# A change to a kernel

A Trainium2 kernel in raw Bass. Each change is traced through the code before it is run; then its result is given, and at the end why.

## The inputs

From the reference program:

~~~python
kernel_name = 'mk_adj_resnorm_d1_adj_512_bc9177'
_drawn_inputs = setup_inputs
def setup_inputs(seed: int = 0):
    np.random.seed(seed)
    _w = jnp.asarray
    def _rec_inputs():
        import jax
        import jax.numpy as jnp
        _gk = jax.random.key(seed)
        x = 7.22e-05 + 1 * jax.random.normal(jax.random.fold_in(_gk, 1), (16, 1024, 512), jnp.float32)
        _w = (1.0 + jnp.arange(1024, dtype=jnp.float32)) ** -0.5
        _w = _w / _w.mean()
        _pij = jnp.clip(0.00390625 * _w[:, None] * _w[None, :], 0.0, 1.0)
        _a = jax.random.uniform(jax.random.fold_in(_gk, 2), (16, 1024, 1024)) < _pij
        adj = _a.astype(jnp.int32)
        return x, adj
    x, adj = _rec_inputs()
    def _L0_gnn_setup():
        import jax, jax.numpy as jnp
        import numpy as np
        EMBED_DIM = 512
        N_HEADS = 8
        HEAD_DIM = EMBED_DIM // N_HEADS
        NEG_INF = -1000000000.0
        key = jax.random.key(seed)
        ks = jax.random.split(key, 10)
        bs, n_agents = (64, 256)
        inputs = jax.random.normal(ks[0], (bs, n_agents, EMBED_DIM), dtype=jnp.float32)
        adj = jax.random.randint(ks[1], (bs, n_agents, n_agents), 0, 2, dtype=jnp.int32)
        s = 1.0 / np.sqrt(EMBED_DIM)
        Wq = jax.random.normal(ks[2], (EMBED_DIM, EMBED_DIM), dtype=jnp.float32) * s
        Wk = jax.random.normal(ks[3], (EMBED_DIM, EMBED_DIM), dtype=jnp.float32) * s
        Wv = jax.random.normal(ks[4], (EMBED_DIM, EMBED_DIM), dtype=jnp.float32) * s
        Wo = jax.random.normal(ks[5], (EMBED_DIM, EMBED_DIM), dtype=jnp.float32) * s
        bq = jnp.zeros((EMBED_DIM,), jnp.float32)
        bk = jnp.zeros((EMBED_DIM,), jnp.float32)
        bv = jnp.zeros((EMBED_DIM,), jnp.float32)
        bo = jnp.zeros((EMBED_DIM,), jnp.float32)
        return {'inputs': inputs, 'adj': adj, 'Wq': Wq, 'bq': bq, 'Wk': Wk, 'bk': bk, 'Wv': Wv, 'bv': bv, 'Wo': Wo, 'bo': bo}
    _L0_gnn_all = _L0_gnn_setup()
    _L0_gnn_in = {k: v for k, v in _L0_gnn_all.items() if k in ('Wq', 'bq', 'Wk', 'bk', 'Wv', 'bv', 'Wo', 'bo', )}
    del _L0_gnn_all
    return {
        "x": x,
        "adj": adj,
        "L0_gnn_Wq": _L0_gnn_in["Wq"],
        "L0_gnn_bq": _L0_gnn_in["bq"],
        "L0_gnn_Wk": _L0_gnn_in["Wk"],
        "L0_gnn_bk": _L0_gnn_in["bk"],
        "L0_gnn_Wv": _L0_gnn_in["Wv"],
        "L0_gnn_bv": _L0_gnn_in["bv"],
        "L0_gnn_Wo": _L0_gnn_in["Wo"],
        "L0_gnn_bo": _L0_gnn_in["bo"],
    }
def setup_inputs(seed=0):
    import zlib
    import numpy as np
    out = dict(_drawn_inputs(seed))
    spreads = {'L0_gnn_bq': (0.0, 0.348),
     'L0_gnn_bk': (0.0, 0.8),
     'L0_gnn_bv': (0.0, 0.1),
     'L0_gnn_bo': (0.0, 0.1)}
    factors = {}
    for name, (base, spread) in spreads.items():
        noise = np.random.default_rng([zlib.crc32(name.encode()), seed]).standard_normal(out[name].shape)
        drawn = base * np.exp(spread * noise) if base else spread * noise
        out[name] = jnp.asarray(drawn.astype(out[name].dtype))
    for name, factor in factors.items():
        out[name] = (out[name] * factor).astype(out[name].dtype)
    return out
~~~

## The kernel

This version passes the check below.

~~~python
import concourse.bass as bass
from concourse import mybir
from contextlib import ExitStack
F32 = mybir.dt.float32
F32R = mybir.dt.float32r
BF16 = mybir.dt.bfloat16
I32 = mybir.dt.int32
ALU = mybir.AluOpType
ACT = mybir.ActivationFunctionType
P = 128
BATCH, N, D = 16, 1024, 512
HEADS = 8
HD = D // HEADS
PAIRS = HEADS // 2
KD = D // P
QT = N // P
HALF = 512
SCALE = HD ** -0.5
MASKED = -1e30
LN_EPS = 1e-5
def until(engine, sem, r, per, count):
    if not isinstance(r, int):
        engine.wait_ge(sem, r * per + count)
    elif r * per + count > 0:
        engine.wait_ge(sem, r * per + count)
def project(nc, x, wq, bq, wk, bk, wv, bv, qk_all, v_all):
    XT_ITEMS, QK_ITEMS, V_ITEMS = QT, 2 * PAIRS * 2, QT
    ITEMS = XT_ITEMS + QK_ITEMS + V_ITEMS
    BANKS = 8
    with ExitStack() as ctx:
        def sb(name, shape, dt):
            return ctx.enter_context(nc.sbuf_tensor(name, shape, dt))
        def sem(name):
            return ctx.enter_context(nc.semaphore(name))
        w_raw = sb("w_raw", [P, 3, KD, D], F32)
        w_hi = sb("w_hi", [P, 3, KD, D], F32R)
        w_lo = sb("w_lo", [P, 3, KD, D], F32R)
        bias_qk = sb("bias_qk", [P, 2, PAIRS], F32)
        bias_v = sb("bias_v", [P, D], F32)
        ident = sb("ident", [P, P], F32)
        x_in = sb("x_in", [P, QT, D], F32)
        xt_hi = sb("xt_hi", [P, KD, N], F32R)
        xt_lo = sb("xt_lo", [P, KD, N], F32R)
        out_qk = sb("out_qk", [P, 2, N], F32)
        out_v = sb("out_v", [P, 2, D], F32)
        bank = [ctx.enter_context(nc.psum_tensor(f"bank{n}", [P, HALF], F32)) for n in range(BANKS)]
        w_in = [sem(f"w_in{n}") for n in range(3)]
        bias_in = sem("bias_in")
        w_hi_done = sem("w_hi_done")
        w_lo_done = sem("w_lo_done")
        ident_zero = sem("ident_zero")
        ident_done = sem("ident_done")
        first_x = [sem(f"first_x{n}") for n in range(2)]
        x_loaded = sem("x_loaded")
        filled = sem("filled")
        hi_done = sem("hi_done")
        emptied = sem("emptied")
        qk_free = [sem(f"qk_free{n}") for n in range(2)]
        v_free = [sem(f"v_free{n}") for n in range(2)]
        block = ctx.enter_context(nc.Block())
        @block.gpsimd
        def _(pool):
            nc.gpsimd.memset(ident[:, :], 0.0).then_inc(ident_zero, 1)
            pool.wait_ge(ident_zero, 1)
            nc.gpsimd.affine_select(out=ident[:, :], in_=ident[:, :], compare_op=ALU.not_equal, fill=1.0,
                                    base=0, pattern=[[-1, P]], channel_multiplier=1).then_inc(ident_done, 1)
            with pool.Fori(1, BATCH) as b:
                pool.wait_ge(filled, b * ITEMS - (ITEMS - XT_ITEMS))
                pool.dma_start(x_in[:, :, :],
                               x[bass.ds(b, 1), :, :].rearrange("o (t p) d -> p (o t) d", p=P)).then_inc(x_loaded, 16)
        @block.sync
        def _(sp):
            def load_first_x(half):
                rows, tiles = slice(half * HALF, (half + 1) * HALF), slice(half * QT // 2, (half + 1) * QT // 2)
                sp.dma_start(x_in[:, tiles, :], x[0, rows, :].rearrange("(t p) d -> p t d", p=P)
                             ).then_inc(first_x[half], 16)
            load_first_x(0)
            for n, w in enumerate((wq, wk, wv)):
                sp.dma_start(w_raw[:, n, :, :], w.rearrange("(k p) n -> p k n", p=P)).then_inc(w_in[n], 16)
                if n == 0:
                    load_first_x(1)
            with nc.allow_non_contiguous_dma(reason="512 bias values, once"):
                for n, v in enumerate((bq, bk)):
                    sp.dma_start(bias_qk[:, n, :], v.rearrange("(g p) -> p g", p=P)).then_inc(bias_in, 16)
            sp.dma_start(bias_v[:, :], bv.rearrange("(a n) -> a n", a=1).to_broadcast([P, D])).then_inc(bias_in, 16)
            with sp.Fori(0, BATCH) as b:
                for g in range(2 * PAIRS):
                    which, pair = g // PAIRS, g % PAIRS
                    sp.wait_ge(emptied, b * ITEMS + (XT_ITEMS + 2 * g + 2))
                    sp.dma_start(qk_all[bass.ds(b, 1), which, pair * P:(pair + 1) * P, :]
                                 .rearrange("o p n -> p (o n)"),
                                 out_qk[:, g % 2, :]).then_inc(qk_free[g % 2], 16)
                for t in range(V_ITEMS):
                    sp.wait_ge(emptied, b * ITEMS + (XT_ITEMS + QK_ITEMS + t + 1))
                    sp.dma_start(v_all[bass.ds(b, 1), t * P:(t + 1) * P, :].rearrange("o p n -> p (o n)"),
                                 out_v[:, t % 2, :]).then_inc(v_free[t % 2], 16)
            for n in range(2):
                sp.wait_ge(qk_free[n], 16 + BATCH * PAIRS * 16)
                sp.wait_ge(v_free[n], 16 + BATCH * V_ITEMS // 2 * 16)
        @block.tensor
        def _(pe):
            pe.wait_ge(ident_done, 1)
            def product(out, parts):
                terms = [(a, b, k) for a, b in ((0, 0), (0, 1), (1, 0)) for k in range(KD)]
                for n, (a, b, k) in enumerate(terms):
                    lhs, rhs = parts(a, b, k)
                    last = nc.tensor.matmul(out, lhs, rhs, start=n == 0, stop=n == len(terms) - 1)
                last.then_inc(filled, 1)
            xt, w = (xt_hi, xt_lo), (w_hi, w_lo)
            def batch(b):
                if not isinstance(b, int):
                    pe.wait_ge(x_loaded, b * 16)
                for t in range(XT_ITEMS):
                    if isinstance(b, int) and t % (XT_ITEMS // 2) == 0:
                        pe.wait_ge(first_x[t // (XT_ITEMS // 2)], 16)
                    until(pe, emptied, b, ITEMS, t - BANKS + 1)
                    for k in range(KD):
                        last = nc.tensor.transpose(bank[t][:, k * P:(k + 1) * P], x_in[:, t, k * P:(k + 1) * P],
                                                   ident[:, :])
                    last.then_inc(filled, 1)
                for n in range(QK_ITEMS):
                    item = XT_ITEMS + n
                    which, pair, half = n // (2 * PAIRS), n // 2 % PAIRS, n % 2
                    if n % (2 * PAIRS) == 0:
                        pe.wait_ge(w_lo_done, which + 1)
                    until(pe, emptied, b, ITEMS, max(item - BANKS + 1, (half + 1) * XT_ITEMS // 2))
                    product(bank[item % BANKS][:, :],
                            lambda i, j, k: (w[i][:, which, k, pair * P:(pair + 1) * P],
                                             xt[j][:, k, half * HALF:(half + 1) * HALF]))
                pe.wait_ge(w_lo_done, 3)
                for t in range(V_ITEMS):
                    item = XT_ITEMS + QK_ITEMS + t
                    until(pe, emptied, b, ITEMS, item - BANKS + 1)
                    product(bank[item % BANKS][:, :],
                            lambda i, j, k: (xt[i][:, k, t * P:(t + 1) * P], w[j][:, 2, k, :]))
            batch(0)
            with pe.Fori(1, BATCH) as b:
                batch(b)
        @block.scalar
        def _(act):
            def split_weight(n):
                act.wait_ge(w_in[n], 16)
                nc.scalar.activation(w_hi[:, n, :, :], w_raw[:, n, :, :], ACT.Copy).then_inc(w_hi_done, 1)
            def batch(b):
                for t in range(XT_ITEMS):
                    if isinstance(b, int) and t == XT_ITEMS // 2:
                        split_weight(0)
                    until(act, filled, b, ITEMS, t + 1)
                    nc.scalar.activation(xt_hi[:, :, t * P:(t + 1) * P],
                                         bank[t][:, :].rearrange("p (k n) -> p k n", k=KD),
                                         ACT.Copy).then_inc(hi_done, 1)
                if isinstance(b, int):
                    split_weight(1)
                    split_weight(2)
            batch(0)
            with act.Fori(1, BATCH) as b:
                batch(b)
        @block.vector
        def _(dve):
            for n in range(2):
                dve.nop().then_inc(qk_free[n], 16)
                dve.nop().then_inc(v_free[n], 16)
            def split_weight(n):
                dve.wait_ge(w_hi_done, n + 1)
                nc.vector.tensor_tensor(w_lo[:, n, :, :], w_raw[:, n, :, :], w_hi[:, n, :, :].bitcast(F32),
                                        ALU.subtract).then_inc(w_lo_done, 1)
            def batch(b):
                for t in range(XT_ITEMS):
                    if isinstance(b, int) and t == XT_ITEMS // 2:
                        split_weight(0)
                    until(dve, hi_done, b, XT_ITEMS, t + 1)
                    nc.vector.tensor_tensor(xt_lo[:, :, t * P:(t + 1) * P],
                                            bank[t][:, :].rearrange("p (k n) -> p k n", k=KD),
                                            xt_hi[:, :, t * P:(t + 1) * P].bitcast(F32),
                                            ALU.subtract).then_inc(emptied, 1)
                if isinstance(b, int):
                    split_weight(1)
                    split_weight(2)
                    dve.wait_ge(bias_in, 48)
                for n in range(QK_ITEMS):
                    item = XT_ITEMS + n
                    g, half = n // 2, n % 2
                    which, pair = g // PAIRS, g % PAIRS
                    if half == 0:
                        until(dve, qk_free[g % 2], b, PAIRS * 16, (g // 2 + 1) * 16)
                    until(dve, filled, b, ITEMS, item + 1)
                    nc.vector.tensor_scalar(out_qk[:, g % 2, half * HALF:(half + 1) * HALF],
                                            bank[item % BANKS][:, :], bias_qk[:, which, pair:pair + 1], None,
                                            ALU.add).then_inc(emptied, 1)
                for t in range(V_ITEMS):
                    item = XT_ITEMS + QK_ITEMS + t
                    until(dve, v_free[t % 2], b, V_ITEMS // 2 * 16, (t // 2 + 1) * 16)
                    until(dve, filled, b, ITEMS, item + 1)
                    nc.vector.tensor_tensor(out_v[:, t % 2, :], bank[item % BANKS][:, :], bias_v[:, :],
                                            ALU.add).then_inc(emptied, 1)
            batch(0)
            with dve.Fori(1, BATCH) as b:
                batch(b)
def attend(nc, x, adj, wo, bo, qk_all, v_all, out):
    ROUND = 2
    ROUNDS = BATCH // ROUND
    FIRST, LAST = 0, ROUNDS - 1
    BT = HEADS * QT
    TILES = ROUND * BT
    UNIT = 4
    PARTS = 2
    UNITS = TILES // UNIT
    BU = BT // UNIT
    ALL_HEADS = ROUND * HEADS
    ALL_PAIRS = ROUND * PAIRS
    MASKS = ROUND * QT
    OUTS = ROUND * QT
    AHEAD = 3
    TAIL = 16
    CH = UNIT // 2 * P
    WO_SLOTS = (16, 24)
    RING = 4
    LOAD_HEAD, K_HI, K_LO, Q_HI, Q_LO = -12, -9, -7, -7, -5
    def out_slot(o):
        return (o // QT + 1) * BT + 11 * (o % QT) // 8
    def mask_slot(n):
        return (n // QT - 1) * BT + 4 + 4 * (n % QT)
    def outs_of(r, t, shift=0):
        return [o for o in range(-OUTS if r is not FIRST else 0, OUTS)
                if out_slot(o) + shift == t]
    def masks_of(r, t, shift=0):
        return [n for n in range(QT, MASKS + QT if r is not LAST else MASKS) if mask_slot(n) + shift == t]
    def rounds(engine, slot):
        for t in range(-AHEAD, TILES):
            slot(FIRST, t)
        with engine.Fori(1, LAST) as r:
            for t in range(TILES):
                slot(r, t)
        for t in range(TILES + TAIL):
            slot(LAST, t)
    def head_at(r, t, step):
        h = (t - step) // QT
        return h if (t - step) % QT == 0 and not (r is FIRST and h < 1) and there(r, h, ALL_HEADS) else None
    def there(r, n, per):
        return not (r is FIRST and n < 0) and not (r is LAST and n >= per)
    with ExitStack() as ctx:
        def sb(name, shape, dt):
            return ctx.enter_context(nc.sbuf_tensor(name, shape, dt))
        def pb(name, shape, dt):
            return ctx.enter_context(nc.psum_tensor(name, shape, dt))
        def sem(name):
            return ctx.enter_context(nc.semaphore(name))
        wo_hi = sb("wo_hi", [P, 2, PAIRS, D], F32R)
        wo_lo = sb("wo_lo", [P, 2, PAIRS, D], F32R)
        bias_o = sb("bias_o", [P, D], F32)
        ident = sb("ident2", [P, P], F32)
        q_stack = sb("q_stack", [P, 2, N], F32R)
        k_hi = sb("k_hi", [P, 2, N], F32R)
        k_lo = sb("k_lo", [P, 2, N], F32R)
        q_raw = sb("q_raw", [P, N], F32)
        k_raw = sb("k_raw", [P, N], F32)
        v_pair = sb("v_pair", [P, 2, QT, P], F32)
        adj_in = sb("adj_in", [P, 2, N], I32)
        mask = sb("mask", [P, ROUND, QT, N], BF16)
        prob = sb("prob", [P, RING, N], F32)
        neg_max = sb("neg_max", [P, RING], F32)
        row_sum = sb("row_sum", [P, RING], F32)
        row_inv = sb("row_inv", [P, RING], F32)
        prob_t = sb("prob_t", [P, 2, QT, 2, CH], F32)
        att_hi = sb("att_hi", [P, PAIRS, 2, 2, CH], F32R)
        att_lo = sb("att_lo", [P, PAIRS, 2, 2, CH], F32R)
        x_res = sb("x_res", [P, 2, D], F32)
        z = sb("z", [P, RING, D], F32)
        wo_raw = z
        stats = sb("stats", [P, 6], F32)
        mean_var = sb("mean_var", [P, RING, 2], F32)
        half_power = sb("half_power", [P, 1], F32)
        var_eps = sb("var_eps", [P, 1], F32)
        neg_mean = sb("neg_mean", [P, 1], F32)
        inv_std = sb("inv_std", [P, 1], F32)
        score = [pb(f"score{n}", [P, N], F32) for n in range(2)]
        turned = [pb(f"turned{n}", [P, HALF], F32) for n in range(2)]
        mixed = pb("mixed", [P, HALF], F32)
        outp = pb("outp", [P, HALF], F32)
        wo_in = sem("wo_in")
        bias_in = sem("bias_o_in")
        wo_hi_done = sem("wo_hi_done")
        wo_lo_done = sem("wo_lo_done")
        ident_zero = sem("ident2_zero")
        ident_done = sem("ident2_done")
        k_in = sem("k_in")
        q_in = sem("q_in")
        k_hi_done = sem("k_hi_done")
        q_hi_done = sem("q_hi_done")
        head_split = sem("head_split")
        v_in = [sem(f"v_in{n}") for n in range(2)]
        adj_in_done = [sem(f"adj_in_done{n}") for n in range(2)]
        x_in = [sem(f"x_in{n}") for n in range(2)]
        edges_made = sem("edges_made")
        masks_made = sem("masks_made")
        scored = sem("scored")
        masked = sem("masked")
        exped = sem("exped")
        inverted = sem("inverted")
        normed = sem("normed")
        transposed = sem("transposed")
        kept = [sem("kept_low"), sem("kept_high")]
        mixed_done = sem("mixed_done")
        att_hi_done = sem("att_hi_done")
        att_done = sem("att_done")
        projected = sem("projected")
        biased = sem("biased")
        summed = sem("summed")
        stat_done = sem("stat_done")
        ready = sem("ready")
        var_done = sem("var_done")
        std_done = sem("std_done")
        finished = sem("finished")
        z_free = [sem(f"z_free{n}") for n in range(RING)]
        block = ctx.enter_context(nc.Block())
        def batch_rows(t, r, n):
            b = r * ROUND + n // QT
            where = slice(b, b + 1) if isinstance(b, int) else bass.ds(b, 1)
            q = n % QT
            return t[where, q * P:(q + 1) * P, :].rearrange("o p n -> p (o n)")
        @block.sync
        def _(sp):
            def load_wo(n):
                if n:
                    sp.wait_ge(wo_lo_done, n)
                for h in range(2):
                    sp.dma_start(wo_raw[h * HD:(h + 1) * HD, :, :],
                                 wo.rearrange("(g two p) n -> two p g n", two=2, p=HD)[(h + n) % 2, :, :, :]
                                 ).then_inc(wo_in, 16)
            def load_head(r, h):
                until(sp, head_split, r, 2 * ALL_HEADS, 2 * h)
                sp.nop(nofuse=True)
                b, rows = r * ROUND + h // HEADS, slice(h % HEADS * HD, (h % HEADS + 1) * HD)
                where = slice(b, b + 1) if isinstance(b, int) else bass.ds(b, 1)
                for dst, which, done in ((k_raw, 1, k_in), (q_raw, 0, q_in)):
                    for n in range(2):
                        sp.dma_start(dst[n * HD:(n + 1) * HD, :],
                                     qk_all[where, which, rows, :].rearrange("o p n -> p (o n)")).then_inc(done, 16)
            def load_v(r, pair):
                until(sp, mixed_done, r, UNITS, (pair - 1) * 4)
                sp.nop(nofuse=True)
                b, cols = r * ROUND + pair // PAIRS, slice(pair % PAIRS * P, (pair % PAIRS + 1) * P)
                where = slice(b, b + 1) if isinstance(b, int) else bass.ds(b, 1)
                sp.dma_start(v_pair[:, pair % 2, :, :],
                             v_all[where, :, cols].rearrange("o (t p) d -> p (o t) d", p=P)
                             ).then_inc(v_in[pair % 2], 16)
            def load_adj(r, n):
                until(sp, masks_made, r, MASKS, n - 1)
                sp.nop(nofuse=True)
                sp.dma_start(adj_in[:, n % 2, :], batch_rows(adj, r, n)).then_inc(adj_in_done[n % 2], 16)
            def load_x(r, o):
                until(sp, summed, r, OUTS, o - 1)
                sp.nop(nofuse=True)
                sp.dma_start(x_res[:, o % 2, :], batch_rows(x, r, o)).then_inc(x_in[o % 2], 16)
            def store(r, o):
                until(sp, finished, r, OUTS, o + 1)
                sp.nop(nofuse=True)
                sp.dma_start(batch_rows(out, r, o), z[:, o % RING, :]).then_inc(z_free[o % RING], 16)
            load_head(FIRST, 0)
            for n in range(2):
                load_adj(FIRST, n)
            load_v(FIRST, 0)
            load_wo(0)
            load_head(FIRST, 1)
            for n in range(2, QT):
                load_adj(FIRST, n)
            def slot(r, t):
                h, pair = (t - LOAD_HEAD) // QT, (t - UNIT) // (2 * QT) + 1
                if r is FIRST and t == WO_SLOTS[1] - 4:
                    load_wo(1)
                    sp.dma_start(bias_o[:, :],
                                 bo.rearrange("(a n) -> a n", a=1).to_broadcast([P, D])).then_inc(bias_in, 16)
                if (t - LOAD_HEAD) % QT == 0 and h > 1 and there(r, h, ALL_HEADS):
                    load_head(r, h)
                if (t - UNIT) % (2 * QT) == 0 and there(r, pair, ALL_PAIRS):
                    load_v(r, pair)
                for n in masks_of(r, t, -3):
                    load_adj(r, n)
                for o in outs_of(r, t, -3):
                    load_x(r, o)
                for o in outs_of(r, t, 3):
                    store(r, o)
            rounds(sp, slot)
            for n in range(RING):
                sp.wait_ge(z_free[n], 16 + ROUNDS * OUTS // RING * 16)
        @block.gpsimd
        def _(pool):
            nc.gpsimd.memset(ident[:, :], 0.0).then_inc(ident_zero, 1)
            pool.wait_ge(ident_zero, 1)
            nc.gpsimd.affine_select(out=ident[:, :], in_=ident[:, :], compare_op=ALU.not_equal, fill=1.0,
                                    base=0, pattern=[[-1, P]], channel_multiplier=1).then_inc(ident_done, 1)
            nc.gpsimd.memset(half_power[:, :], -0.5).then_inc(ident_done, 1)
            def make_mask(r, n):
                until(pool, adj_in_done[n % 2], r, MASKS // 2 * 16, (n // 2 + 1) * 16)
                until(pool, masked, r, TILES, (n // QT - 1) * BT)
                pool.nop(nofuse=True)
                where = mask[:, n // QT % 2, n % QT, :]
                nc.gpsimd.tensor_scalar(where, adj_in[:, n % 2, :], 1.0, 0.0, ALU.min, ALU.max).then_inc(edges_made, 1)
                until(pool, edges_made, r, MASKS, n + 1 - QT)
                pool.nop(nofuse=True)
                nc.gpsimd.tensor_scalar(where, where, -MASKED, MASKED, ALU.mult, ALU.add).then_inc(masks_made, 1)
            def normalise(r, t):
                until(pool, inverted, r, TILES, t + 1)
                pool.nop(nofuse=True)
                nc.gpsimd.tensor_scalar(prob[:, t % RING, :], prob[:, t % RING, :],
                                        row_inv[:, t % RING:t % RING + 1], 1.0,
                                        ALU.mult, ALU.mult).then_inc(normed, 1)
            def finish(r, o):
                until(pool, ready, r, OUTS, o + 1)
                until(pool, finished, r, OUTS, o)
                pool.nop(nofuse=True)
                nc.gpsimd.tensor_scalar(var_eps[:, :], mean_var[:, o % RING, 1:2], LN_EPS, None,
                                        ALU.add).then_inc(var_done, 1)
                nc.gpsimd.tensor_scalar(neg_mean[:, :], mean_var[:, o % RING, 0:1], -1.0, None,
                                        ALU.mult).then_inc(var_done, 1)
                until(pool, var_done, r, 2 * OUTS, 2 * (o + 1))
                nc.gpsimd.tensor_tensor(inv_std[:, :], var_eps[:, :], half_power[:, :], ALU.pow).then_inc(std_done, 1)
                until(pool, std_done, r, OUTS, o + 1)
                pool.nop(nofuse=True)
                nc.gpsimd.tensor_scalar(z[:, o % RING, :], z[:, o % RING, :], neg_mean[:, :], inv_std[:, :],
                                        ALU.add, ALU.mult).then_inc(finished, 1)
            pool.wait_ge(ident_done, 2)
            def slot(r, t):
                for o in outs_of(r, t, 1):
                    finish(r, o)
                if there(r, t + AHEAD - 1, TILES):
                    normalise(r, t + AHEAD - 1)
                for n in masks_of(r, t):
                    make_mask(r, n)
            rounds(pool, slot)
        @block.tensor
        def _(pe):
            pe.wait_ge(ident_done, 2)
            def scores(r, t):
                h, q = t // QT, t % QT
                buf = h % 2
                if q == 0:
                    until(pe, head_split, r, 2 * ALL_HEADS, 2 * (h + 1))
                until(pe, masked, r, TILES, t - 1)
                for n, k in enumerate((k_hi, k_lo)):
                    for half in range(2):
                        cols = slice(half * HALF, (half + 1) * HALF)
                        last = nc.tensor.matmul(score[t % 2][:, cols], q_stack[:, buf, q * P:(q + 1) * P],
                                                k[:, buf, cols], start=n == 0, stop=n == 1)
                last.then_inc(scored, 1)
            def turn(r, t):
                until(pe, normed, r, TILES, t + 1)
                for half in range(2):
                    until(pe, kept[half], r, TILES, t)
                    for n in range(4):
                        k = half * 4 + n
                        last = nc.tensor.transpose(turned[half][:, n * P:(n + 1) * P],
                                                   prob[:, t % RING, k * P:(k + 1) * P], ident[:, :])
                    last.then_inc(transposed, 1)
            def mix(r, u, part):
                h = u * UNIT // QT
                pair = h // 2
                if part == 0:
                    if u % 4 == 0:
                        until(pe, v_in[pair % 2], r, ALL_PAIRS // 2 * 16, (pair // 2 + 1) * 16)
                    for half in range(2):
                        until(pe, kept[half], r, TILES, (u + 1) * UNIT)
                    until(pe, att_done, r, UNITS, u)
                for k in range(QT // PARTS * part, QT // PARTS * (part + 1)):
                    for n in range(2):
                        chunk = n if h % 2 == 0 else 1 - n
                        last = nc.tensor.matmul(mixed[n * HD:(n + 1) * HD, 0:CH],
                                                v_pair[:, pair % 2, k, h % 2 * HD:(h % 2 + 1) * HD],
                                                prob_t[:, u % 2, k, chunk, :], start=k == 0, stop=k == QT - 1)
                if part == PARTS - 1:
                    last.then_inc(mixed_done, 1)
            def project_out(r, o):
                q = o % QT
                of_head, chunk, off = q // 4, q % 4 // 2, q % 2 * P
                if r is FIRST and o == 0:
                    pe.wait_ge(wo_lo_done, 2)
                until(pe, att_done, r, UNITS, (o // QT + 1) * BU - 1 + of_head)
                until(pe, biased, r, OUTS, o)
                att, w = (att_hi, att_lo), (wo_hi, wo_lo)
                terms = [(a, c, g) for a, c in ((0, 0), (0, 1), (1, 0)) for g in range(PAIRS)]
                for n, (a, c, g) in enumerate(terms):
                    last = nc.tensor.matmul(outp[:, :], att[a][:, g, of_head, chunk, off:off + P],
                                            w[c][:, chunk, g, :], start=n == 0, stop=n == len(terms) - 1)
                last.then_inc(projected, 1)
            def slot(r, t):
                u, step = t // UNIT - 1, UNIT // PARTS
                if there(r, t + AHEAD, TILES):
                    scores(r, t + AHEAD)
                if t % step == step - 1 and there(r, u, UNITS):
                    mix(r, u, t % UNIT // step)
                if t >= 0 and there(r, t, TILES):
                    turn(r, t)
                for o in outs_of(r, t):
                    project_out(r, o)
            rounds(pe, slot)
        def turned_out(half, t):
            in_unit = t % UNIT
            off = in_unit % 2 * P
            return prob_t[:, t // UNIT % 2, half * 4:half * 4 + 4, in_unit // 2, off:off + P]
        def att_part(att, u, n):
            h = u * UNIT // QT
            chunk = n if h % 2 == 0 else 1 - n
            return att[n * HD:(n + 1) * HD, h % HEADS // 2, u % 2, chunk, :]
        @block.scalar
        def _(act):
            def split_wo(n):
                act.wait_ge(wo_in, 32 * (n + 1))
                nc.scalar.activation(wo_hi[:, n, :, :], wo_raw[:, :, :], ACT.Copy).then_inc(wo_hi_done, 1)
            def head_hi(dst, raw, loaded, done, r, h):
                until(act, loaded, r, 32 * ALL_HEADS, 32 * (h + 1))
                until(act, scored, r, TILES, (h - 1) * QT)
                nc.scalar.activation(dst[:, h % 2, :], raw[:, :], ACT.Copy).then_inc(done, 1)
            def k_high(r, h):
                head_hi(k_hi, k_raw, k_in, k_hi_done, r, h)
            def q_high(r, h):
                head_hi(q_stack, q_raw, q_in, q_hi_done, r, h)
            def exponential(r, t):
                until(act, masked, r, TILES, t + 1)
                nc.scalar.activation(prob[:, t % RING, :], prob[:, t % RING, :], ACT.Exp,
                                     bias=neg_max[:, t % RING:t % RING + 1], scale=-1.0,
                                     accum_out=row_sum[:, t % RING:t % RING + 1]).then_inc(exped, 1)
            def keep_low(r, t):
                until(act, transposed, r, 2 * TILES, 2 * t + 1)
                if t % UNIT == 0:
                    until(act, mixed_done, r, UNITS, t // UNIT - 1)
                nc.scalar.activation(turned_out(0, t), turned[0][:, :].rearrange("p (k n) -> p k n", k=4),
                                     ACT.Copy).then_inc(kept[0], 1)
            def att_high(r, u):
                until(act, mixed_done, r, UNITS, u + 1)
                if u % BU < 2:
                    until(act, projected, r, OUTS, (u // BU - 1) * QT + (u % 2 + 1) * 4)
                for n in range(2):
                    nc.scalar.activation(att_part(att_hi, u, n), mixed[n * HD:(n + 1) * HD, 0:CH],
                                         ACT.Copy).then_inc(att_hi_done, 1)
            def slot(r, t):
                u = t // UNIT - 2
                if t % UNIT == 0 and there(r, u, UNITS):
                    att_high(r, u)
                if there(r, t + AHEAD - 1, TILES):
                    exponential(r, t + AHEAD - 1)
                if head_at(r, t, K_HI) is not None:
                    k_high(r, head_at(r, t, K_HI))
                if head_at(r, t, Q_HI) is not None:
                    q_high(r, head_at(r, t, Q_HI))
                if t >= 0 and there(r, t, TILES):
                    keep_low(r, t)
                if r is FIRST and t in WO_SLOTS:
                    split_wo(WO_SLOTS.index(t))
            k_high(FIRST, 0)
            q_high(FIRST, 0)
            rounds(act, slot)
        @block.vector
        def _(dve):
            def split_wo(n):
                dve.wait_ge(wo_hi_done, n + 1)
                nc.vector.tensor_tensor(wo_lo[:, n, :, :], wo_raw[:, :, :], wo_hi[:, n, :, :].bitcast(F32),
                                        ALU.subtract).then_inc(wo_lo_done, 1)
            def k_low(r, h):
                until(dve, k_hi_done, r, ALL_HEADS, h + 1)
                nc.vector.tensor_tensor(k_lo[:, h % 2, :], k_raw[:, :], k_hi[:, h % 2, :].bitcast(F32),
                                        ALU.subtract).then_inc(head_split, 1)
            def q_low(r, h):
                until(dve, q_hi_done, r, ALL_HEADS, h + 1)
                low = slice(HD, P)
                nc.vector.tensor_tensor(q_stack[low, h % 2, :], q_raw[low, :], q_stack[low, h % 2, :].bitcast(F32),
                                        ALU.subtract).then_inc(head_split, 1)
            def first_mask(n):
                dve.wait_ge(adj_in_done[n % 2], (n // 2 + 1) * 16)
                nc.vector.tensor_scalar(mask[:, 0, n, :], adj_in[:, n % 2, :], 0.0, MASKED,
                                        ALU.is_le, ALU.mult).then_inc(masks_made, 1)
            def mask_and_max(r, t):
                j, q = t // BT, t % QT
                if r is FIRST and t < QT:
                    first_mask(t)
                if t % BT < QT:
                    until(dve, masks_made, r, MASKS, j * QT + q + 1)
                until(dve, scored, r, TILES, t + 1)
                until(dve, transposed, r, 2 * TILES, 2 * (t - (RING - 1)))
                dve.nop(nofuse=True)
                nc.vector.tensor_tensor_reduce(out=prob[:, t % RING, :], in0=score[t % 2][:, :],
                                               in1=mask[:, j % 2, q, :], scale=-SCALE, scalar=3e38,
                                               op0=ALU.add, op1=ALU.min,
                                               accum_out=neg_max[:, t % RING:t % RING + 1]).then_inc(masked, 1)
            def invert(r, t):
                until(dve, exped, r, TILES, t + 1)
                nc.vector.reciprocal(row_inv[:, t % RING:t % RING + 1],
                                     row_sum[:, t % RING:t % RING + 1]).then_inc(inverted, 1)
            def keep_high(r, t):
                until(dve, transposed, r, 2 * TILES, 2 * t + 2)
                if t % UNIT == 0:
                    until(dve, mixed_done, r, UNITS, t // UNIT - 1)
                nc.vector.tensor_copy(turned_out(1, t), turned[1][:, :].rearrange("p (k n) -> p k n", k=4)
                                      ).then_inc(kept[1], 1)
            def att_low(r, u):
                until(dve, att_hi_done, r, 2 * UNITS, 2 * (u + 1))
                for n in range(2):
                    last = nc.vector.tensor_tensor(att_part(att_lo, u, n), mixed[n * HD:(n + 1) * HD, 0:CH],
                                                   att_part(att_hi, u, n).bitcast(F32), ALU.subtract)
                last.then_inc(att_done, 1)
            def add_norm(r, o):
                if r is FIRST and o == 0:
                    dve.wait_ge(bias_in, 16)
                until(dve, projected, r, OUTS, o + 1)
                until(dve, z_free[o % RING], r, OUTS // RING * 16, (o // RING + 1) * 16)
                nc.vector.tensor_tensor(z[:, o % RING, :], outp[:, :], bias_o[:, :], ALU.add).then_inc(biased, 1)
                until(dve, biased, r, OUTS, o + 1)
                until(dve, x_in[o % 2], r, OUTS // 2 * 16, (o // 2 + 1) * 16)
                nc.vector.scalar_tensor_tensor(out=z[:, o % RING, :], in0=z[:, o % RING, :], scalar=0.0,
                                               in1=x_res[:, o % 2, :],
                                               op0=ALU.max, op1=ALU.add).then_inc(summed, 1)
                until(dve, summed, r, OUTS, o + 1)
                nc.vector.bn_stats(out=stats[:, :], in_=z[:, o % RING, :]).then_inc(stat_done, 1)
                until(dve, stat_done, r, OUTS, o + 1)
                dve.nop(nofuse=True)
                nc.vector.bn_aggr(out=mean_var[:, o % RING, :], in_=stats[:, :]).then_inc(ready, 1)
            for n in range(RING):
                dve.nop().then_inc(z_free[n], 16)
            def slot(r, t):
                u = t // UNIT - 2
                if t % UNIT == 0 and there(r, u, UNITS):
                    att_low(r, u)
                if there(r, t + AHEAD, TILES):
                    mask_and_max(r, t + AHEAD)
                if there(r, t + AHEAD - 1, TILES):
                    invert(r, t + AHEAD - 1)
                if head_at(r, t, K_LO) is not None:
                    k_low(r, head_at(r, t, K_LO))
                if head_at(r, t, Q_LO) is not None:
                    q_low(r, head_at(r, t, Q_LO))
                if t >= 0 and there(r, t, TILES):
                    keep_high(r, t)
                if r is FIRST and t - 1 in WO_SLOTS:
                    split_wo(WO_SLOTS.index(t - 1))
                for o in outs_of(r, t):
                    add_norm(r, o)
            k_low(FIRST, 0)
            q_low(FIRST, 0)
            rounds(dve, slot)
def build(nc, x, adj, wq, bq, wk, bk, wv, bv, wo, bo, out):
    qk_all = nc.dram_tensor("qk_all", (BATCH, 2, D, N), F32, kind="Internal").ap()
    v_all = nc.dram_tensor("v_all", (BATCH, N, D), F32, kind="Internal").ap()
    project(nc, x, wq, bq, wk, bk, wv, bv, qk_all, v_all)
    attend(nc, x, adj, wo, bo, qk_all, v_all, out)
_INS = ['x', 'adj', 'L0_gnn_Wq', 'L0_gnn_bq', 'L0_gnn_Wk', 'L0_gnn_bk', 'L0_gnn_Wv', 'L0_gnn_bv', 'L0_gnn_Wo',
        'L0_gnn_bo']
def kernel(**inputs):
    import numpy as _np
    import concourse.bacc as _bacc
    from concourse import mybir as _mybir
    from concourse.bass_utils import run_bass_kernel_spmd as _run
    nc = _bacc.Bacc("TRN2", target_bir_lowering=False, num_devices=1)
    arrays, args = {}, []
    for name in _INS:
        a = _np.ascontiguousarray(inputs[name])
        arrays[f"in_{name}_dram"] = a
        args.append(nc.dram_tensor(f"in_{name}_dram", a.shape, _mybir.dt.from_np(a.dtype), kind="ExternalInput").ap())
    out = nc.dram_tensor("out_0_dram", (BATCH, N, D), _mybir.dt.float32, kind="ExternalOutput").ap()
    build(nc, *args, out)
    r = _run(nc, [arrays], core_ids=[0])
    return r.results[0]["out_0_dram"]
~~~

## The check

Each version is built for the chip and then run in the instruction-level simulator with its race detector on. The run must end, and the outputs must be finite and agree with the reference within bounds. A version can fail by a data race, a semaphore race, a deadlock, NaN or inf, wrong values, a read of memory that it has not written, or a refusal by the build. The simulator fills memory that was never written with NaN and refuses most reads of bytes that still belong to an earlier tile. The race detector takes semaphore waits and drains, with what follows from them, as order. Queue order serves between TensorE's matmuls and transposes, except in the row-tile case below; on another engine it does not order a compute instruction's write after an earlier compute instruction's read, whatever the distance. It also counts as data races, when nothing orders them, two engines on one PSUM bank and 32-partition quadrant, reads included; two matmuls from different row tiles of one tiling mode into one bank and quadrant; and two Pool instructions in which different Q7 cores both read or both write the same 16 partitions, the cores being counted from each operand's start partition. A wait on an engine's compute instruction covers its earlier compute instructions. Most reads of SBUF or PSUM bytes last written under another tensor's name are refused, padding included.

## Change 1, to the kernel above

~~~diff
--- before.py
+++ after.py
@@ -287,7 +287,8 @@
         q_in = sem("q_in")
         k_hi_done = sem("k_hi_done")
         q_hi_done = sem("q_hi_done")
-        head_split = sem("head_split")
+        k_split = sem("k_split")
+        q_split = sem("q_split")
         v_in = [sem(f"v_in{n}") for n in range(2)]
         adj_in_done = [sem(f"adj_in_done{n}") for n in range(2)]
         x_in = [sem(f"x_in{n}") for n in range(2)]
@@ -328,7 +329,8 @@
                                  wo.rearrange("(g two p) n -> two p g n", two=2, p=HD)[(h + n) % 2, :, :, :]
                                  ).then_inc(wo_in, 16)
             def load_head(r, h):
-                until(sp, head_split, r, 2 * ALL_HEADS, 2 * h)
+                until(sp, k_split, r, ALL_HEADS, h)
+                until(sp, q_split, r, ALL_HEADS, h)
                 sp.nop(nofuse=True)
                 b, rows = r * ROUND + h // HEADS, slice(h % HEADS * HD, (h % HEADS + 1) * HD)
                 where = slice(b, b + 1) if isinstance(b, int) else bass.ds(b, 1)
@@ -405,6 +407,11 @@
                 nc.gpsimd.tensor_scalar(prob[:, t % RING, :], prob[:, t % RING, :],
                                         row_inv[:, t % RING:t % RING + 1], 1.0,
                                         ALU.mult, ALU.mult).then_inc(normed, 1)
+            def q_low(r, h):
+                until(pool, q_hi_done, r, ALL_HEADS, h + 1)
+                low = slice(HD, P)
+                nc.gpsimd.tensor_tensor(q_stack[low, h % 2, :], q_raw[low, :], q_stack[low, h % 2, :].bitcast(F32),
+                                        ALU.subtract).then_inc(q_split, 1)
             def finish(r, o):
                 until(pool, ready, r, OUTS, o + 1)
                 until(pool, finished, r, OUTS, o)
@@ -425,8 +432,11 @@
                     finish(r, o)
                 if there(r, t + AHEAD - 1, TILES):
                     normalise(r, t + AHEAD - 1)
+                if head_at(r, t, Q_LO) is not None:
+                    q_low(r, head_at(r, t, Q_LO))
                 for n in masks_of(r, t):
                     make_mask(r, n)
+            q_low(FIRST, 0)
             rounds(pool, slot)
         @block.tensor
         def _(pe):
@@ -435,7 +445,8 @@
                 h, q = t // QT, t % QT
                 buf = h % 2
                 if q == 0:
-                    until(pe, head_split, r, 2 * ALL_HEADS, 2 * (h + 1))
+                    until(pe, k_split, r, ALL_HEADS, h + 1)
+                    until(pe, q_split, r, ALL_HEADS, h + 1)
                 until(pe, masked, r, TILES, t - 1)
                 for n, k in enumerate((k_hi, k_lo)):
                     for half in range(2):
@@ -558,12 +569,7 @@
             def k_low(r, h):
                 until(dve, k_hi_done, r, ALL_HEADS, h + 1)
                 nc.vector.tensor_tensor(k_lo[:, h % 2, :], k_raw[:, :], k_hi[:, h % 2, :].bitcast(F32),
-                                        ALU.subtract).then_inc(head_split, 1)
-            def q_low(r, h):
-                until(dve, q_hi_done, r, ALL_HEADS, h + 1)
-                low = slice(HD, P)
-                nc.vector.tensor_tensor(q_stack[low, h % 2, :], q_raw[low, :], q_stack[low, h % 2, :].bitcast(F32),
-                                        ALU.subtract).then_inc(head_split, 1)
+                                        ALU.subtract).then_inc(k_split, 1)
             def first_mask(n):
                 dve.wait_ge(adj_in_done[n % 2], (n // 2 + 1) * 16)
                 nc.vector.tensor_scalar(mask[:, 0, n, :], adj_in[:, n % 2, :], 0.0, MASKED,
@@ -625,8 +631,6 @@
                     invert(r, t + AHEAD - 1)
                 if head_at(r, t, K_LO) is not None:
                     k_low(r, head_at(r, t, K_LO))
-                if head_at(r, t, Q_LO) is not None:
-                    q_low(r, head_at(r, t, Q_LO))
                 if t >= 0 and there(r, t, TILES):
                     keep_high(r, t)
                 if r is FIRST and t - 1 in WO_SLOTS:
@@ -634,7 +638,6 @@
                 for o in outs_of(r, t):
                     add_norm(r, o)
             k_low(FIRST, 0)
-            q_low(FIRST, 0)
             rounds(dve, slot)
 def build(nc, x, adj, wq, bq, wk, bk, wv, bv, wo, bo, out):
     qk_all = nc.dram_tensor("qk_all", (BATCH, 2, D, N), F32, kind="Internal").ap()
~~~

### Trace

1. The diff, hunk by hunk.
- Semaphores: `head_split` is replaced by `k_split` and `q_split`; one semaphore more.
- `load_head` on SP waits for `k_split >= r*16 + h` and `q_split >= r*16 + h` in place of `head_split >= r*32 + 2h`; it guards `k_raw` and `q_raw`.
- A new `q_low` on Pool: reads `q_raw[64:128]`, reads and writes `q_stack[64:128, h % 2]`, increments `q_split`.
- Pool's `slot` calls `q_low` at `Q_LO`, after `normalise`; `q_low(FIRST, 0)` precedes `rounds`.
- PE `scores` waits on both new semaphores at `h + 1`.
- DVE `k_low` increments `k_split`; DVE loses `q_low`, its slot call and its first call. The removed block held one wait, on `q_hi_done`.

2. Are the operands legal on Pool? All three are SBUF, so PSUM is not involved. The inputs are F32 and start at partition 64. The output `q_stack[low, h % 2, :]` has dtype F32R and is not bitcast. In the passing code only ACT and DVE write F32R tensors; every Pool output is F32 or BF16. Whether a GpSimd `tensor_tensor` may write float32r, the Trainium skill does not say. The question stays open as a possible refusal.

3. Counts. `ALL_HEADS` = 16. `head_at(r, t, -5)` gives h = (t+5)/8 when t+5 is a multiple of 8.
- FIRST: t = -3..127 gives t = 3 (h=1) up to t = 123 (h=16); with the pre-call for h=0 that is 17 increments.
- Middle round r: t = 3..123, h = 1..16, 16 increments; h=16 is head 0 of the next round, with buffer 16 % 2 = 0.
- LAST (r=7): h = 1..15.
The total is 17 + 6·16 + 15 = 128. After head (r, h), `q_split` = 16r + h + 1. With `K_LO` = -7, t = 1 gives h=1 and t = 121 gives h=16, so `k_split` counts the same way. PE's last wait, r=7, h=15, asks for 128 on both, and both reach it.

4. Who writes what Pool reads? `q_raw` is written by the two DMAs on `q_in`. ACT `q_high` waits `q_in >= 32(h+1)`, copies into `q_stack[:, h % 2]` and increments `q_hi_done`. Pool's `until(pool, q_hi_done, r, ALL_HEADS, h + 1)` covers the copy and, through ACT's wait, the DMAs. For r=0, h=0 the value is 1 > 0, so the wait is emitted. PE's earlier reads of the buffer (head h-2) are ordered by ACT's `until(act, scored, r, TILES, (h - 1) * QT)`, which also precedes the Pool write.

5. Reload of the raw buffers. `load_head(r, h)` waits for `q_split >= 16r + h`, meaning Pool finished head h-1, and Pool's read followed ACT's read of the same bytes. `k_split >= 16r + h` does the same for `k_raw`. For `load_head(FIRST, 1)` both values are 1. At slot t=4, (4+12)/8 = 2 loads h=2 and waits for 2. In middle rounds t=4 gives h=2, t=116 gives h=16 and t=124 gives h=17, waiting for 16r+17, which Pool reaches at its t=123. Each semaphore has one incrementing engine, by 1, so no value can be met by a different increment. `k_in` and `q_in` cannot be overfilled either: load h+1 is issued only after both splits of head h, which follow ACT's waits on those values.

6. PE reads. `scores(r, t)` at q == 0 waits for both splits at h+1, so `k_lo`, `k_hi` and both halves of `q_stack` are complete. ACT's next write to that buffer, for head h+2, waits `scored >= (h+1)*8`, after those matmuls, which follow Pool's write. That chain orders the overwrite after the Pool access.

7. What did DVE's removed wait on `q_hi_done` cover? It told DVE of ACT's progress at slot 8h-7: `exponential` up to tile 8h-5, `keep_low` up to tile 8h-8, `att_high`. DVE's `invert` waits on `exped` every slot and `att_low` on `att_hi_done`. At slot 8h-5, just before the removed wait, `invert` waits for the exponential of tile 8h-3, issued in ACT's slot 8h-5, which comes after `q_high` of slot 8h-7 and covers it. Only the pre-call differs: DVE's first `mask_and_max` waits `scored >= 1`, which follows `q_split >= 1` and so `q_hi_done >= 1`. Nothing is lost.

8. Deadlock? Take h=1. Pool slot 3 runs `normalise(5)` and then `q_low(1)`. `normalise(5)` needs `invert(5)` (DVE slot 3), which needs the exponential of tile 5 and `mask_and_max(5)`, which needs `scores(5)` (PE slot 2, head 0) and `transposed >= 4` (tiles 0 and 1). None of these needs `q_low(1)`. `q_hi_done >= 2` comes from ACT slot 1, needing `load_head(FIRST, 1)`, which needs `q_split >= 1` from Pool's pre-call. That pre-call waits only for `ident_zero >= 1` and `ident_done >= 2` (both Pool's own) and `q_hi_done >= 1`. PE asks for head 1 in `scores(8)` at slot 5, after Pool's slot 3.
On SP, `load_head(FIRST, 1)` follows `load_wo(0)` (no wait) and precedes `load_adj(2..7)`; the Pool pre-call needs none of these. In a middle round SP at t=4 waits for Pool's slot 3. Earlier Pool work includes `finish(o)` at `out_slot + 1`, whose `load_x` sits at `out_slot - 3`, and `make_mask(n)`, whose `load_adj` sits at `mask_slot - 3`; both are earlier on SP than the blocking `load_head`. `add_norm` waits on `z_free` from the store of o-4: `out_slot` offsets are 0, 1, 2, 4, 5, 6, 8, 9, so for a `finish` at slot 3 (offset 2) the store belongs to the previous batch, far earlier. For Pool slot 11 (SP t=12), the last `finish` is at slot 10 (q=7), needing the store of q=3 at slot 7. No cycle forms.

9. Pool neighbours and Q7 cores. The check counts cores from each operand's start partition, so `q_low` maps partitions 64-127 to cores 0-3, while `normalise` maps them to cores 4-7. The neighbours touch `prob`, `row_inv`, `mask`, `adj_in`, `z` and the small statistics tensors, never `q_raw` or `q_stack`. Successive `q_low` instructions use the same start partition and therefore the same cores, and are ordered through `q_split`, the reload and `q_hi_done`. If the rule went by partitions alone, without shared bytes, `normalise(5)` and `q_low(1)` would both write partitions 64-79 from different cores with no wait between them: `normed` is not waited on there. The Trainium skill ("GPSIMD Engine Reference") describes the hazard as one core reading data that another core wrote, which requires shared bytes. The check's wording, however, lists "both read or both write the same 16 partitions" as a race in addition to the ordinary ones. In the passing code every Pool operand starts at partition 0, so this is the first place where cores and partitions are offset.

10. Is the neighbour ordered some other way? At slot 8h-5 `normalise(8h-3)` writes `prob` on all 128 partitions. The only wait before `q_low` is on `q_hi_done`, from ACT's slot 8h-7, which knows at most `turn` of tile 8h-8 and so `normed` up to that tile. `normalise(8h-3)` is unordered with `q_low`, and so is the next `normalise`, which waits on `inverted` only. At the pre-call, `ident_done >= 2` orders the memsets, but `normalise(0)` is ordered via `scored` and `q_split`. The first unordered pair would be in FIRST near slot 3. The two instructions address different tensors, so no byte is shared.

11. Weighing. Counts, data hazards and progress all close. The arithmetic is the same fp32 subtraction. Two risks remain: the build refusing the F32R output on Pool (step 2), met first if it applies, and the Q7 rule firing on the offset operand (steps 9 and 10), which needs the detector to disregard byte ranges. Neither is certain from the printed lines. The riskiest new access is the in-place Pool write of `q_stack[low, h % 2, :]`, closed by `until(pool, q_hi_done, r, ALL_HEADS, h + 1)` before it and `until(pe, q_split, r, ALL_HEADS, h + 1)` after it. The forecast is a pass.

Verdict before the run: it passes the check (chance of passing: 66 in 100).

### Result

The version failed with a data race.

~~~text
RaceCondition: Serialization hazard (Pool instruction with Q7 core 4 reading SBUF partitions 64-79 then Pool instruction with Q7 core 0 reading SBUF partitions 64-79): the earlier instruction is Pool instruction #33 and engine Pool is only synchronized with Pool instructions through #30 when the current instruction issues; two Q7 cores both reading, or both writing, the same 16 SBUF partitions at the same time can corrupt data and hang the Pool engine (seen on trn2 hardware). Make the Pool engine wait for the earlier instruction's completion before it issues the current one.
Earlier instruction:
I-2559 :  PL TensorScalarPtr out=[dt.float32@prob_set+1024:[[4096, 128], [1, 1024]]] in=[dt.float32@prob_set+1024:[[4096, 128], [1, 1024]], dt.float32@row_inv_set+1:[[4, 128], [1, 1]], 1] op0=AluOpType.mult reverse0=False op1=AluOpType.mult reverse1=False apply_transpose=False is_tensor_scalar_addr=False is_scalar_tensor_tensor=False is_tensor_tensor_scan=False negate_second_output=False  update:S[normed]++1
Current instruction:
I-2561 :  PL TensorTensor wait:S[q_hi_done]>=2 out=[dt.float32r@q_stack_set+132096:[[2048, 64], [1, 1024]]] in=[dt.float32@q_raw_set+65536:[[1024, 64], [1, 1024]], dt.float32@q_stack_set+132096:[[2048, 64], [1, 1024]]] op=AluOpType.subtract  update:S[q_split]++1
~~~

## Trying a fix

Steps 9 and 10 found it. Instruction #33 is `normalise(5)` on `prob`; the current one is `q_low(1)`, whose operands start at partition 64, so Q7 core 0 meets core 4 on partitions 64-79. Starting `low` at partition 0 matches the cores before and after it; the stacked halves are interchangeable.

~~~diff
--- before.py
+++ after.py
@@ -410,5 +410,5 @@
             def q_low(r, h):
                 until(pool, q_hi_done, r, ALL_HEADS, h + 1)
-                low = slice(HD, P)
+                low = slice(0, HD)
                 nc.gpsimd.tensor_tensor(q_stack[low, h % 2, :], q_raw[low, :], q_stack[low, h % 2, :].bitcast(F32),
                                         ALU.subtract).then_inc(q_split, 1)
~~~

All Pool operands now start at partition 0, so equal partitions mean equal cores. `load_head` duplicates Q and K in both halves, and the 128-row contraction only adds low before high. Waits and counts stay unchanged; `q_high` still precedes the subtraction and `q_split` still guards the score reads. The remaining risks are a later race not reached by the first run and float32r rounding on Pool. A pass is likely. Chance of passing: 88 in 100.

The patched version passed the check.

The run confirms that `low = slice(0, HD)` clears the message and keeps the results within bounds; no chip ran it. It cures the fault: `q_low` now has the core mapping of its Pool neighbours, with no wait added. The subtraction stays on Pool and no overlap is given up. Only the order of the stacked halves changes. The code shows no other Pool operand with a nonzero start partition.

## Why change 1 failed

The check's text gives the rule: two Pool instructions that nothing orders race when different Q7 cores both read or both write the same 16 partitions, with the cores counted from each operand's start partition. It needs no shared bytes. Before the change every Pool operand started at partition 0, so neighbours without a wait still met on the same cores.

The message reports corruption and hangs seen on trn2; chip not run.

The trace in hindsight. Step 10 discounted the pair with "The two instructions address different tensors, so no byte is shared", and step 11 said the rule "needs the detector to disregard byte ranges". The check's text names "the same 16 partitions", with no mention of bytes. With `slice(HD, P)` and no Pool wait on `normed`, the race was certain, so "Neither is certain from the printed lines" in step 11 was false for the Q7 rule. Step 9 quoted "both read or both write" but worked out only the writes; the message reports the reads.

Step 10's bound on ACT's knowledge holds: `keep_low(8h-8)` follows `turn(8h-8)`, and so `normed` up to that tile. Step 10 left out that the wait on `inverted` inside `normalise(8h-3)` carries Pool further, through ACT's `keep_low(8h-6)` to `normalise(8h-6)`. That is still short of tile 8h-3, which fits the message's #30 against #33.

Step 2 is closed: the build accepted the float32r output on Pool, and the patched version passed with it. The counts of step 3 (128) hold.

To carry over. When an instruction whose operands start at a nonzero partition is moved to Pool, compare its core-to-partition mapping with every Pool neighbour that no semaphore orders. An unordered pair in which different cores both read, or both write, the same 16 partitions fails the check even when the tensors differ.
